# A change to a kernel

A Trainium2 kernel in raw Bass. Each change is traced through the code before it is run; then its result is given, and at the end why.

## The inputs

From the reference program:

~~~python
kernel_name = 'mk_prb_d1_jaxref_r8_8176f8'
_drawn_inputs = setup_inputs
def setup_inputs(seed: int=0):
    np.random.seed(seed)
    _w = jnp.asarray
    def _L0_attn_setup():
        import jax, jax.numpy as jnp
        import numpy as np
        B, S, D, H, DH = (4, 256, 128, 16, 64)
        SCALE = 1.0 / DH ** 0.5
        LN_EPS = 1e-05
        def _layer_norm(x, gamma, beta):
            mu = jnp.mean(x, axis=-1, keepdims=True)
            var = jnp.mean(jnp.square(x - mu), axis=-1, keepdims=True)
            return gamma * (x - mu) * jax.lax.rsqrt(var + LN_EPS) + beta
        key = jax.random.key(seed)
        ks = jax.random.split(key, 5)
        h = jax.random.normal(ks[0], (B, S, D), dtype=jnp.float32)
        Wq = SCALE * jax.random.normal(ks[1], (D, H * DH), dtype=jnp.float32)
        Wk = SCALE * jax.random.normal(ks[2], (D, H * DH), dtype=jnp.float32)
        Wv = SCALE * jax.random.normal(ks[3], (D, H * DH), dtype=jnp.float32)
        Wo = SCALE * jax.random.normal(ks[4], (H * DH, D), dtype=jnp.float32)
        gamma = jnp.ones((D,), dtype=jnp.float32)
        beta = jnp.zeros((D,), dtype=jnp.float32)
        return {'h': h, 'Wq': Wq, 'Wk': Wk, 'Wv': Wv, 'Wo': Wo, 'gamma': gamma, 'beta': beta}
    _L0_attn_in = _L0_attn_setup()
    def _L0_ffn_setup():
        import jax, jax.numpy as jnp
        import numpy as np
        D_MODEL, D_FF, N_EXPERTS, TOP_K = (128, 256, 8, 2)
        B, S = (2, 256)
        key = jax.random.key(seed)
        ks = jax.random.split(key, 6)
        sd = 1.0 / np.sqrt(D_MODEL)
        sf = 1.0 / np.sqrt(D_FF)
        return {'x': jax.random.normal(ks[0], (B, S, D_MODEL), jnp.float32), 'router_w': jax.random.normal(ks[1], (N_EXPERTS, D_MODEL), jnp.float32) * sd, 'gate_w': jax.random.normal(ks[2], (N_EXPERTS, D_MODEL, D_FF), jnp.float32) * sd, 'gate_b': jnp.zeros((N_EXPERTS, D_FF), jnp.float32), 'up_w': jax.random.normal(ks[3], (N_EXPERTS, D_MODEL, D_FF), jnp.float32) * sd, 'up_b': jnp.zeros((N_EXPERTS, D_FF), jnp.float32), 'down_w': jax.random.normal(ks[4], (N_EXPERTS, D_FF, D_MODEL), jnp.float32) * sf, 'down_b': jnp.zeros((N_EXPERTS, D_MODEL), jnp.float32)}
    _L0_ffn_in = _L0_ffn_setup()
    _d = {'L0_attn_h': _L0_attn_in['h'], 'L0_attn_Wq': _L0_attn_in['Wq'], 'L0_attn_Wk': _L0_attn_in['Wk'], 'L0_attn_Wv': _L0_attn_in['Wv'], 'L0_attn_Wo': _L0_attn_in['Wo'], 'L0_attn_gamma': _L0_attn_in['gamma'], 'L0_attn_beta': _L0_attn_in['beta'], 'L0_ffn_router_w': _L0_ffn_in['router_w'], 'L0_ffn_gate_w': _L0_ffn_in['gate_w'], 'L0_ffn_gate_b': _L0_ffn_in['gate_b'], 'L0_ffn_up_w': _L0_ffn_in['up_w'], 'L0_ffn_up_b': _L0_ffn_in['up_b'], 'L0_ffn_down_w': _L0_ffn_in['down_w'], 'L0_ffn_down_b': _L0_ffn_in['down_b']}
    _x0 = _d['L0_attn_h']
    _d['L0_attn_h'] = jax.random.normal(jax.random.fold_in(jax.random.key(seed), 1), (4, 512, 128), dtype=_x0.dtype)
    del _x0
    return _d
def setup_inputs(seed=0):
    import zlib
    import numpy as np
    out = dict(_drawn_inputs(seed))
    spreads = {'L0_attn_gamma': (1.0, 0.2),
     'L0_attn_beta': (0.0, 0.1),
     'L0_ffn_gate_b': (0.0, 0.339),
     'L0_ffn_up_b': (0.0, 0.336),
     'L0_ffn_down_b': (0.0, 0.1)}
    factors = {}
    for name, (base, spread) in spreads.items():
        noise = np.random.default_rng([zlib.crc32(name.encode()), seed]).standard_normal(out[name].shape)
        drawn = base * np.exp(spread * noise) if base else spread * noise
        out[name] = jnp.asarray(drawn.astype(out[name].dtype))
    for name, factor in factors.items():
        out[name] = (out[name] * factor).astype(out[name].dtype)
    return out
~~~

## The kernel

This version passes the check below.

~~~python
from contextlib import ExitStack
import concourse.bass as bass
from concourse import mybir
ALU = mybir.AluOpType
ACT = mybir.ActivationFunctionType
AX = mybir.AxisListType
F32 = mybir.dt.float32
F32R = mybir.dt.float32r
P = 128
B, S, D = 4, 512, 128
T = B * S
NT = T // P
TB = S // P
DH = 64
NP = 8
E = 8
F = 256
NF = F // P
EPS = 1e-5
SCALE = DH ** -0.5
def layer_kernel(nc: bass.Bass, x, wq, wk, wv, wo, gamma, beta, router_w,
                 gate_w, gate_b, up_w, up_b, down_w, down_b, out):
    xr = x.rearrange("b (t p) d -> p (b t) d", p=P)
    outr = out.rearrange("b (t p) d -> p (b t) d", p=P)
    with ExitStack() as ctx:
        def sb(stack, name, shape, dt=F32):
            return stack.enter_context(nc.sbuf_tensor(name, shape, dt))
        def sem(name):
            return ctx.enter_context(nc.semaphore(name))
        ident = sb(ctx, "ident", [P, P])
        ones = sb(ctx, "ones", [P, P])
        x_in = sb(ctx, "x_in", [P, NT, D])
        xn = sb(ctx, "xn", [P, NT, D])
        xt_hi = sb(ctx, "xt_hi", [P, T], F32R)
        xt_lo = sb(ctx, "xt_lo", [P, T], F32R)
        gb = sb(ctx, "gb", [P, 2, D])
        logit = sb(ctx, "logit", [P, NT, E])
        biast = sb(ctx, "biast", [P, 2, E * NF])
        down_bias = sb(ctx, "down_bias", [E, D])
        small = sb(ctx, "small", [P, 8, NT])
        psum = ctx.enter_context(nc.psum_tensor("psum", [P, 8, 512], F32))
        prepare_phase(nc, ctx, sb, sem, psum, ident, ones, x_in, xn, xt_hi, xt_lo, gb, logit, biast,
                      down_bias, small, xr, wq, wk, wv, wo, gamma, beta, router_w, gate_b, up_b, down_b)
        experts_phase(nc, sb, sem, psum, ident, ones, x_in, xn, xt_hi, xt_lo, gb, logit, biast, down_bias,
                      small, gate_w, up_w, down_w, outr)
def prepare_phase(nc, ctx, sb, sem, psum, ident, ones, x_in, xn, xt_hi, xt_lo, gb, logit, biast,
                  down_bias, small, xr, wq, wk, wv, wo, gamma, beta, router_w, gate_b, up_b, down_b):
    with ExitStack() as att:
        wqk = sb(att, "wqk", [P, 2, NP * P])
        wo_sb = sb(att, "wo_sb", [P, NP, D])
        v_all = sb(att, "v_all", [P, NT, NP * P])
        wqk_hi = sb(att, "wqk_hi", [P, 2, P], F32R)
        wqk_lo = sb(att, "wqk_lo", [P, 2, P], F32R)
        x_loaded = [sem(f"x_loaded{b}") for b in range(B)]
        wv_loaded = sem("wv_loaded")
        rows_loaded = sem("rows_loaded")
        weights_loaded = sem("weights_loaded")
        const_made = sem("const_made")
        wv_split = sem("wv_split")
        stat_step = sem("stat_step")
        var_ready = sem("var_ready")
        root_ready = sem("root_ready")
        xn_ready = sem("xn_ready")
        xt_turned = sem("xt_turned")
        xt_copied = sem("xt_copied")
        xt_hi_ready = sem("xt_hi_ready")
        xt_lo_ready = sem("xt_lo_ready")
        rows_turned = sem("rows_turned")
        rows_kept = sem("rows_kept")
        logits_ready = sem("logits_ready")
        logits_kept = sem("logits_kept")
        v_ready = sem("v_ready")
        v_kept_act = sem("v_kept_act")
        v_kept_dve = sem("v_kept_dve")
        w_split = sem("w_split")
        with ExitStack() as prep:
            xt = sb(prep, "xt", [P, T])
            rwt = sb(prep, "rwt", [P, E])
            wv_in = sb(prep, "wv_in", [P, NP * P])
            wv_hi = sb(prep, "wv_hi", [P, NP * P], F32R)
            wv_lo = sb(prep, "wv_lo", [P, NP * P], F32R)
            rows = sb(prep, "rows", [P, 3, D])
            grow = sb(prep, "grow", [1, 2, D])
            stats = sb(prep, "stats", [P, NT, 6])
            mv = sb(prep, "mv", [P, NT, 2])
            block = prep.enter_context(nc.Block())
            bank_x, bank_v = 0, 4
            bias_rows, router_rows = rows[0:2 * E * NF, 0, :], rows[0:E, 1, :]
            @block.sync
            def _(sp):
                for b in range(B):
                    sp.dma_start(x_in[:, TB * b:TB * b + TB, :], xr[:, TB * b:TB * b + TB, :])\
                      .then_inc(x_loaded[b], 16)
                sp.dma_start(wv_in[:, :], wv).then_inc(wv_loaded, 16)
                sp.dma_start(wqk[:, 0, :], wq).then_inc(weights_loaded, 16)
                sp.dma_start(wqk[:, 1, :], wk).then_inc(weights_loaded, 16)
                sp.dma_start(wo_sb[:, :, :], wo.rearrange("(n f) d -> f n d", f=P)).then_inc(weights_loaded, 16)
            @block.gpsimd
            def _(pool):
                pool.memset(ident[:, :], 0.0).then_inc(const_made, 1)
                pool.memset(ones[:, :], 1.0).then_inc(const_made, 1)
                pool.wait_ge(const_made, 2)
                pool.affine_select(out=ident[:, :], in_=ident[:, :], compare_op=ALU.not_equal, fill=1.0,
                                   base=0, pattern=[[-1, P]], channel_multiplier=1).then_inc(const_made, 1)
                pool.wait_ge(wv_loaded, 16)
                pool.tensor_copy(wv_hi[:, :], wv_in[:, :]).then_inc(wv_split, 1)
                pool.wait_ge(wv_split, 1)
                pool.tensor_tensor(wv_lo[:, :], wv_in[:, :], wv_hi[:, :].bitcast(F32), ALU.subtract)\
                    .then_inc(wv_split, 1)
            @block.scalar
            def _(act):
                act.dma_start(rows[0:E * NF, 0, :], gate_b.rearrange("e (c p) -> (e c) p", p=P))\
                   .then_inc(rows_loaded, 16)
                act.dma_start(rows[E * NF:2 * E * NF, 0, :], up_b.rearrange("e (c p) -> (e c) p", p=P))\
                   .then_inc(rows_loaded, 16)
                act.dma_start(router_rows, router_w).then_inc(rows_loaded, 16)
                act.dma_start(grow[:, 0, :], gamma.rearrange("(a n) -> a n", a=1)).then_inc(rows_loaded, 16)
                act.dma_start(grow[:, 1, :], beta.rearrange("(a n) -> a n", a=1)).then_inc(rows_loaded, 16)
                act.dma_start(down_bias[:, :], down_b).then_inc(rows_loaded, 16)
                for b in range(B):
                    act.wait_ge(var_ready, b + 1)
                    act.activation(small[:, 1, TB * b:TB * b + TB], small[:, 0, TB * b:TB * b + TB], ACT.Sqrt)\
                       .then_inc(root_ready, 1)
                for b in range(B):
                    act.wait_ge(xt_turned, b + 1)
                    act.activation(xt_hi[:, S * b:S * b + S], psum[:, bank_x + b, :], ACT.Copy)\
                       .then_inc(xt_hi_ready, 1)
                    act.activation(xt[:, S * b:S * b + S], psum[:, bank_x + b, :], ACT.Copy)\
                       .then_inc(xt_copied, 1)
                for t in range(NT):
                    act.wait_ge(v_ready, 2 * t + 1)
                    act.activation(v_all[:, t, 0:512], psum[:, bank_v + 2 * (t % 2), :], ACT.Copy)\
                       .then_inc(v_kept_act, 1)
            @block.vector
            def _(dve):
                step = 0
                for b in range(B):
                    g = slice(TB * b, TB * b + TB)
                    dve.wait_ge(x_loaded[b], 16)
                    for t in range(TB * b, TB * b + TB):
                        dve.bn_stats(stats[:, t, :], x_in[:, t, :]).then_inc(stat_step, 1)
                    step += TB
                    dve.wait_ge(stat_step, step)
                    for t in range(TB * b, TB * b + TB):
                        dve.bn_aggr(mv[:, t, :], stats[:, t, :]).then_inc(stat_step, 1)
                    step += TB
                    dve.wait_ge(stat_step, step)
                    dve.tensor_scalar(small[:, 0, g], mv[:, g, 1], EPS, None, ALU.add).then_inc(var_ready, 1)
                for b in range(B):
                    g = slice(TB * b, TB * b + TB)
                    dve.wait_ge(root_ready, b + 1)
                    step = reciprocal_root(dve, small, g, stat_step, step)
                    for t in range(TB * b, TB * b + TB):
                        dve.tensor_scalar(xn[:, t, :], x_in[:, t, :], mv[:, t, 0:1], small[:, 2, t:t + 1],
                                          ALU.subtract, ALU.mult).then_inc(xn_ready, 1)
                dve.wait_ge(weights_loaded, 48)
                dve.tensor_copy(wqk_hi[:, :, :], wqk[:, :, 0:P]).then_inc(w_split, 1)
                dve.wait_ge(w_split, 1)
                dve.tensor_tensor(wqk_lo[:, :, :], wqk[:, :, 0:P], wqk_hi[:, :, :].bitcast(F32), ALU.subtract)\
                   .then_inc(w_split, 1)
                for b in range(B):
                    dve.wait_ge(xt_hi_ready, b + 1)
                    dve.wait_ge(xt_copied, b + 1)
                    dve.tensor_tensor(xt_lo[:, S * b:S * b + S], psum[:, bank_x + b, :],
                                      xt_hi[:, S * b:S * b + S].bitcast(F32), ALU.subtract)\
                       .then_inc(xt_lo_ready, 1)
                dve.wait_ge(rows_turned, 1)
                dve.tensor_copy(biast[:, :, :].rearrange("p a n -> p (a n)"), psum[:, bank_x, 0:2 * E * NF])\
                   .then_inc(rows_kept, 1)
                dve.tensor_copy(rwt[:, :], psum[:, bank_x, 64:64 + E]).then_inc(rows_kept, 1)
                dve.tensor_copy(gb[:, :, :].rearrange("p a n -> p (a n)"), psum[:, bank_x, 128:128 + 2 * D])\
                   .then_inc(rows_kept, 1)
                for t in range(NT):
                    dve.wait_ge(v_ready, 2 * t + 2)
                    dve.tensor_copy(v_all[:, t, 512:1024], psum[:, bank_v + 1 + 2 * (t % 2), :])\
                       .then_inc(v_kept_dve, 1)
                dve.wait_ge(logits_ready, 1)
                dve.tensor_copy(logit[:, :, :].rearrange("p t e -> p (t e)"), psum[:, bank_x, 0:NT * E])\
                   .then_inc(logits_kept, 1)
            @block.tensor
            def _(pe):
                pe.wait_ge(const_made, 3)
                for b in range(B):
                    for k in range(TB):
                        pe.wait_ge(xn_ready, TB * b + k + 1)
                        mm = pe.transpose(psum[:, bank_x + b, P * k:P * k + P], xn[:, TB * b + k, :], ident[:, :])
                    mm.then_inc(xt_turned, 1)
                pe.wait_ge(rows_loaded, 96)
                pe.wait_ge(xt_lo_ready, 1)
                n = 2 * E * NF
                pe.transpose(psum[:, bank_x, 0:n], bias_rows, ident[0:n, 0:n])
                pe.transpose(psum[:, bank_x, 64:64 + E], router_rows, ident[0:E, 0:E])
                for a in range(2):
                    mm = pe.matmul(psum[:, bank_x, 128 + D * a:128 + D * a + D], ones[0:1, :], grow[:, a, :],
                                   start=True, stop=True)
                mm.then_inc(rows_turned, 1)
                pe.wait_ge(wv_split, 2)
                for t in range(NT):
                    pe.wait_ge(xt_lo_ready, t // TB + 1)
                    for half in range(2):
                        if t >= 2:
                            pe.wait_ge((v_kept_act, v_kept_dve)[half], t - 1)
                        bank = psum[:, bank_v + half + 2 * (t % 2), :]
                        cols, tok = slice(512 * half, 512 * half + 512), slice(P * t, P * t + P)
                        pe.matmul(bank, xt_hi[:, tok], wv_hi[:, cols], start=True, stop=False)
                        pe.matmul(bank, xt_hi[:, tok], wv_lo[:, cols], start=False, stop=False)
                        pe.matmul(bank, xt_lo[:, tok], wv_hi[:, cols], start=False, stop=True).then_inc(v_ready, 1)
                pe.wait_ge(rows_kept, 3)
                for t in range(NT):
                    mm = pe.matmul(psum[:, bank_x, E * t:E * t + E], xt[:, P * t:P * t + P], rwt[:, :],
                                   start=True, stop=True)
                mm.then_inc(logits_ready, 1)
        attention_phase(nc, att, sb, sem, psum, ident, ones, xn, xt_hi, xt_lo, wqk, wo_sb, v_all,
                        wqk_hi, wqk_lo, w_split)
def reciprocal_root(dve, small, g, stat_step, step):
    dve.reciprocal(small[:, 2, g], small[:, 1, g]).then_inc(stat_step, 1)
    dve.wait_ge(stat_step, step + 1)
    dve.tensor_tensor(small[:, 3, g], small[:, 2, g], small[:, 2, g], ALU.mult).then_inc(stat_step, 1)
    dve.wait_ge(stat_step, step + 2)
    dve.tensor_tensor(small[:, 3, g], small[:, 3, g], small[:, 0, g], ALU.mult).then_inc(stat_step, 1)
    dve.wait_ge(stat_step, step + 3)
    dve.tensor_scalar(small[:, 3, g], small[:, 3, g], -0.5, 1.5, ALU.mult, ALU.add).then_inc(stat_step, 1)
    dve.wait_ge(stat_step, step + 4)
    dve.tensor_tensor(small[:, 2, g], small[:, 2, g], small[:, 3, g], ALU.mult).then_inc(stat_step, 1)
    dve.wait_ge(stat_step, step + 5)
    return step + 5
def attention_phase(nc, att, sb, sem, psum, ident, ones, xn, xt_hi, xt_lo, wqk, wo_sb, v_all,
                    wqk_hi, wqk_lo, w_split):
    k_stack = sb(att, "k_stack", [P, 2, 2, S], F32R)
    q_stack = sb(att, "q_stack", [P, 2, 2, S], F32R)
    k_ones = sb(att, "k_ones", [DH + 2, 2, 2, S], F32R)
    q_max = sb(att, "q_max", [DH + 2, 2, 2, S], F32R)
    v_pair = sb(att, "v_pair", [P, 2, TB, P])
    probs = sb(att, "probs", [P, 2, TB, 2, S])
    psums = sb(att, "psums", [P, 3, 2, S])
    o_norm = sb(att, "o_norm", [P, S])
    inv_den = sb(att, "inv_den", [P, S])
    guess = sb(att, "guess", [P, S])
    o_raw = sb(att, "o_raw", [P, 2, S])
    share = sb(att, "share", [P, S])
    q_top = sb(att, "q_top", [P, 2, 2 * TB])
    neg = sb(att, "neg", [2 * TB, 2, 2, P], F32R)
    sc_bank, mx_bank = 0, 4
    q_bank, k_bank = mx_bank, mx_bank + 1
    o_psum = psum[:, 6, :]
    den_psum = psum[:, 7, :]
    turned = psum[0:2 * TB, q_bank, 0:P]
    ones_set = sem("ones_set")
    qk_ready = sem("qk_ready")
    hi_ready = sem("hi_ready")
    copied = [sem(f"copied{par}") for par in range(2)]
    o_copied = sem("o_copied")
    lo_ready = sem("lo_ready")
    top_scores = sem("top_scores")
    top_ready = sem("top_ready")
    top_turned = sem("top_turned")
    neg_ready = sem("neg_ready")
    max_rows = sem("max_rows")
    scores_ready = sem("scores_ready")
    probs_ready = sem("probs_ready")
    v_copied = [sem(f"v_copied{par}") for par in range(2)]
    part_sums = sem("part_sums")
    sums_ready = sem("sums_ready")
    pv_done = sem("pv_done")
    den_ready = sem("den_ready")
    log_ready = sem("log_ready")
    guess_ready = sem("guess_ready")
    inv_ready = sem("inv_ready")
    o_ready = sem("o_ready")
    wo_ready = sem("wo_ready")
    share_copied = sem("share_copied")
    added = sem("added")
    LAST = NP * B - 1
    def after(pair, b, n):
        return not isinstance(pair, int) or 4 * pair + b >= n
    def walk(eng, unit):
        for b in range(B):
            unit(0, b, 2)
        with eng.Fori(1, NP - 1) as pair:
            for b in range(B):
                unit(pair, b, 2)
        for b in range(B):
            unit(NP - 1, b, min(2, B - 1 - b))
    def following(pair, b, by=1):
        return (pair, b + by) if b + by < B else (pair + 1, b + by - B)
    def preceding(pair, b, by=1):
        return (pair, b - by) if b >= by else (pair - 1, b - by + B)
    with ExitStack() as run:
        block = run.enter_context(nc.Block())
        @block.tensor
        def _(pe):
            def project(pair, b):
                u, tok = 4 * pair + b, slice(S * b, S * b + S)
                pe.wait_ge(w_split, 2 * (pair + 1))
                for which, bank in ((1, k_bank), (0, q_bank)):
                    o = psum[:, bank, :]
                    if which == 0 and after(pair, b, 2):
                        pe.wait_ge(neg_ready, 2 * u)
                    elif which == 0 and after(pair, b, 1):
                        pe.wait_ge(neg_ready, 2)
                    pe.matmul(o, wqk_hi[:, which, :], xt_hi[:, tok], start=True, stop=False)
                    pe.matmul(o, wqk_lo[:, which, :], xt_hi[:, tok], start=False, stop=False)
                    pe.matmul(o, wqk_hi[:, which, :], xt_lo[:, tok], start=False, stop=True).then_inc(qk_ready, 1)
            def scores_for_max(pair, b, js):
                u, par = 4 * pair + b, b % 2
                for j in js:
                    h, qt = j // TB, j % TB
                    if j == 0:
                        pe.wait_ge(lo_ready, 4 * u + 4)
                    if j >= 2:
                        pe.wait_ge(top_ready, 8 * u + j - 1)
                    pe.matmul(psum[:, mx_bank + j % 2, :], q_stack[0:DH, par, h, P * qt:P * qt + P],
                              k_ones[0:DH, par, h, :], start=True, stop=True).then_inc(top_scores, 1)
            def turn_max(pair, b):
                u, par = 4 * pair + b, b % 2
                pe.wait_ge(top_ready, 8 * u + 8)
                pe.transpose(turned, q_top[:, par, :], ident[:, :]).then_inc(top_turned, 1)
            def scores_stacked(u, par, kt):
                for h in range(2):
                    pe.matmul(psum[:, sc_bank + 2 * (kt % 2) + h, :], k_stack[:, par, h, P * kt:P * kt + P],
                              q_stack[:, par, h, :], start=True, stop=False)
            def scores_rest(u, par, kt):
                for h in range(2):
                    mm = pe.matmul(psum[:, sc_bank + 2 * (kt % 2) + h, :], k_ones[:, par, h, P * kt:P * kt + P],
                                   q_max[:, par, h, :], start=False, stop=True)
                mm.then_inc(scores_ready, 1)
            def values(u, par, kt):
                for h in range(2):
                    mm = pe.matmul(o_psum[DH * h:DH * h + DH, :], v_pair[:, par, kt, DH * h:DH * h + DH],
                                   probs[:, par, kt, h, :], start=(kt == 0), stop=(kt == TB - 1))
                if kt == TB - 1:
                    mm.then_inc(pv_done, 1)
            def denominators(u, u_par):
                pe.wait_ge(sums_ready, u + 1)
                for h in range(2):
                    mm = pe.matmul(den_psum[DH * h:DH * h + DH, :], ones[:, 0:DH], psums[:, u_par, h, :],
                                   start=True, stop=True)
                mm.then_inc(den_ready, 1)
            def output_share(pair, b):
                u, par = 4 * pair + b, b % 2
                pe.wait_ge(o_ready, u + 1)
                for t in range(TB):
                    mm = pe.matmul(o_psum[:, P * t:P * t + P], o_norm[:, P * t:P * t + P],
                                   wo_sb[:, pair, :], start=True, stop=True)
                mm.then_inc(wo_ready, 1)
            def unit(pair, b, left):
                u, par = 4 * pair + b, b % 2
                pe.wait_ge(copied[par], 16 * (u - par) + 32)
                scores_stacked(u, par, 0)
                scores_stacked(u, par, 1)
                pe.wait_ge(max_rows, 32 * u + 32)
                scores_rest(u, par, 0)
                scores_rest(u, par, 1)
                if after(pair, b, 1):
                    pe.wait_ge(o_copied, u)
                if after(pair, b, 2):
                    output_share(*preceding(pair, b, 2))
                if left:
                    scores_for_max(*following(pair, b), range(0, 2))
                if after(pair, b, 1):
                    denominators(u - 1, 1 - par)
                if left:
                    scores_for_max(*following(pair, b), range(2, 3))
                pe.wait_ge(probs_ready, 4 * u + 1)
                scores_stacked(u, par, 2)
                scores_rest(u, par, 2)
                if left:
                    scores_for_max(*following(pair, b), range(3, 5))
                pe.wait_ge(probs_ready, 4 * u + 2)
                scores_stacked(u, par, 3)
                scores_rest(u, par, 3)
                if left:
                    scores_for_max(*following(pair, b), range(5, 6))
                pe.wait_ge(v_copied[par], 8 * (u - par) + 16)
                if after(pair, b, 2):
                    pe.wait_ge(share_copied, u - 1)
                values(u, par, 0)
                if left:
                    scores_for_max(*following(pair, b), range(6, 8))
                values(u, par, 1)
                pe.wait_ge(probs_ready, 4 * u + 3)
                values(u, par, 2)
                if left:
                    turn_max(*following(pair, b))
                pe.wait_ge(probs_ready, 4 * u + 4)
                values(u, par, 3)
                if left > 1:
                    project(*following(pair, b, 2))
            project(0, 0)
            scores_for_max(0, 0, range(8))
            turn_max(0, 0)
            project(0, 1)
            walk(pe, unit)
            pe.wait_ge(o_copied, LAST + 1)
            output_share(NP - 1, B - 2)
            denominators(LAST, 1)
            pe.wait_ge(share_copied, LAST)
            output_share(NP - 1, B - 1)
        @block.scalar
        def _(act):
            def upper(pair, b):
                u, par = 4 * pair + b, b % 2
                act.wait_ge(qk_ready, 2 * u + 1)
                for h in range(2):
                    act.activation(k_ones[0:DH, par, h, :], psum[DH * h:DH * h + DH, k_bank, :], ACT.Copy)\
                       .then_inc(hi_ready, 1)
                act.wait_ge(qk_ready, 2 * u + 2)
                for h in range(2):
                    act.activation(q_stack[0:DH, par, h, :], psum[DH * h:DH * h + DH, q_bank, :], ACT.Copy)\
                       .then_inc(hi_ready, 1)
            def copy_output(u, par):
                act.wait_ge(pv_done, u + 1)
                act.activation(o_raw[:, par, :], o_psum, ACT.Copy).then_inc(o_copied, 1)
            def guess_inverse(u):
                act.wait_ge(den_ready, u + 1)
                act.activation(guess[:, :], den_psum, ACT.Ln).then_inc(log_ready, 1)
                act.wait_ge(log_ready, u + 1)
                act.activation(guess[:, :], guess[:, :], ACT.Exp, scale=-1.0).then_inc(guess_ready, 1)
            def copy_share(u, first):
                act.wait_ge(wo_ready, u + 1)
                if not first:
                    act.wait_ge(added, u)
                act.activation(share[:, :], o_psum, ACT.Copy).then_inc(share_copied, 1)
            def exponent(u, par, kt):
                act.wait_ge(scores_ready, 4 * u + kt + 1)
                act.activation(probs[:, par, kt, :, :], psum[:, sc_bank + 2 * (kt % 2):sc_bank + 2 * (kt % 2) + 2, :],
                               ACT.Exp, scale=SCALE).then_inc(probs_ready, 1)
            def unit(pair, b, left):
                u, par = 4 * pair + b, b % 2
                if after(pair, b, 2):
                    act.wait_ge(sums_ready, u - 1)
                exponent(u, par, 0)
                exponent(u, par, 1)
                if after(pair, b, 2):
                    copy_share(u - 2, not after(pair, b, 3))
                if after(pair, b, 1):
                    guess_inverse(u - 1)
                exponent(u, par, 2)
                exponent(u, par, 3)
                copy_output(u, par)
                if left > 1:
                    upper(*following(pair, b, 2))
            act.preload_act_table_set("natural_log_exp_and_others")
            upper(0, 0)
            upper(0, 1)
            walk(act, unit)
            copy_share(LAST - 1, False)
            guess_inverse(LAST)
            copy_share(LAST, False)
        @block.vector
        def _(dve):
            def lower(pair, b):
                u, par = 4 * pair + b, b % 2
                for h in range(2):
                    dve.wait_ge(hi_ready, 4 * u + h + 1)
                    dve.tensor_tensor(k_stack[DH:P, par, h, :], psum[DH * h:DH * h + DH, k_bank, :],
                                      k_ones[0:DH, par, h, :].bitcast(F32), ALU.subtract).then_inc(lo_ready, 1)
                for h in range(2):
                    dve.wait_ge(hi_ready, 4 * u + h + 3)
                    dve.tensor_tensor(q_max[0:DH, par, h, :], psum[DH * h:DH * h + DH, q_bank, :],
                                      q_stack[0:DH, par, h, :].bitcast(F32), ALU.subtract).then_inc(lo_ready, 1)
            def maxima(pair, b, js):
                u, par = 4 * pair + b, b % 2
                for j in js:
                    dve.wait_ge(top_scores, 8 * u + j + 1)
                    dve.tensor_reduce(q_top[:, par, j:j + 1], psum[:, mx_bank + j % 2, :], AX.X, ALU.max)\
                       .then_inc(top_ready, 1)
            def negate(pair, b):
                u, par = 4 * pair + b, b % 2
                dve.wait_ge(top_turned, u + 1)
                dve.tensor_scalar(neg[:, par, 0, :], turned, -1.0, None, ALU.mult).then_inc(neg_ready, 1)
                dve.wait_ge(neg_ready, 2 * u + 1)
                dve.scalar_tensor_tensor(out=neg[:, par, 1, :], in0=turned, scalar=-1.0,
                                         in1=neg[:, par, 0, :].bitcast(F32), op0=ALU.mult, op1=ALU.subtract)\
                   .then_inc(neg_ready, 1)
            def invert(u):
                dve.wait_ge(guess_ready, u + 1)
                dve.tensor_tensor(inv_den[:, :], den_psum, guess[:, :], ALU.mult).then_inc(inv_ready, 1)
                dve.wait_ge(inv_ready, 2 * u + 1)
                dve.scalar_tensor_tensor(out=inv_den[:, :], in0=inv_den[:, :], scalar=2.0, in1=guess[:, :],
                                         op0=ALU.subtract, op1=ALU.mult).then_inc(inv_ready, 1)
            def split_weights(pair, u):
                dve.wait_ge(qk_ready, 2 * u + 2)
                src = wqk[:, :, bass.ds(pair * P, P)]
                dve.tensor_copy(wqk_hi[:, :, :], src).then_inc(w_split, 1)
                dve.wait_ge(w_split, 2 * pair + 1)
                dve.tensor_tensor(wqk_lo[:, :, :], src, wqk_hi[:, :, :].bitcast(F32), ALU.subtract)\
                   .then_inc(w_split, 1)
            def unit(pair, b, left):
                u = 4 * pair + b
                if left:
                    maxima(*following(pair, b), range(8))
                    negate(*following(pair, b))
                if after(pair, b, 1):
                    invert(u - 1)
                if left > 1:
                    lower(*following(pair, b, 2))
                if b == 1 and not (isinstance(pair, int) and pair == NP - 1):
                    split_weights(pair + 1, u + 2)
            dve.memset(k_ones[DH:DH + 2, :, :, :].rearrange("r a h s -> r (a h s)").bitcast(F32), 1.0)\
               .then_inc(ones_set, 1)
            lower(0, 0)
            maxima(0, 0, range(8))
            dve.wait_ge(ones_set, 1)
            negate(0, 0)
            lower(0, 1)
            walk(dve, unit)
            invert(LAST)
        @block.gpsimd
        def _(pool):
            def normalise(u, par):
                pool.wait_ge(o_copied, u + 1)
                pool.wait_ge(inv_ready, 2 * u + 2)
                pool.tensor_tensor(o_norm[:, :], o_raw[:, par, :], inv_den[:, :], ALU.mult).then_inc(o_ready, 1)
            def add_share(u, b, first):
                pool.wait_ge(share_copied, u + 1)
                if not first:
                    pool.wait_ge(added, u)
                total = xn[:, TB * b:TB * b + TB, :].rearrange("p t d -> p (t d)")
                pool.tensor_tensor(total, total, share[:, :], ALU.subtract).then_inc(added, 1)
            def unit(pair, b, left):
                u, par = 4 * pair + b, b % 2
                if after(pair, b, 2):
                    add_share(u - 2, (b + 2) % B, not after(pair, b, 3))
                pool.wait_ge(probs_ready, 4 * u + 2)
                if after(pair, b, 1):
                    pool.wait_ge(sums_ready, u)
                pool.tensor_tensor(psums[:, par, :, :], probs[:, par, 0, :, :], probs[:, par, 1, :, :], ALU.add)\
                    .then_inc(part_sums, 1)
                pool.wait_ge(probs_ready, 4 * u + 4)
                pool.tensor_tensor(psums[:, 2, :, :], probs[:, par, 2, :, :], probs[:, par, 3, :, :], ALU.add)\
                    .then_inc(part_sums, 1)
                pool.wait_ge(part_sums, 2 * u + 2)
                pool.tensor_tensor(psums[:, par, :, :], psums[:, par, :, :], psums[:, 2, :, :], ALU.add)\
                    .then_inc(sums_ready, 1)
                if after(pair, b, 1):
                    normalise(u - 1, 1 - par)
            walk(pool, unit)
            add_share(LAST - 1, B - 2, False)
            normalise(LAST, 1)
            add_share(LAST, B - 1, False)
        @block.sync
        def _(sp):
            def move_max(pair, b):
                u, par = 4 * pair + b, b % 2
                for part in range(2):
                    sp.wait_ge(neg_ready, 2 * u + part + 1)
                    row = q_max[DH + part:DH + part + 1, par, :, :].rearrange("r h (t q) -> r (h t) q", q=P)
                    sp.dma_start(row.bitcast(F32), neg[:, par, part, :].bitcast(F32)).then_inc(max_rows, 16)
            def copy_upper(pair, b):
                u, par = 4 * pair + b, b % 2
                sp.wait_ge(hi_ready, 4 * u + 2)
                sp.dma_start(k_stack[0:DH, par, :, :].bitcast(F32), k_ones[0:DH, par, :, :].bitcast(F32))\
                  .then_inc(copied[par], 16)
                sp.wait_ge(hi_ready, 4 * u + 4)
                sp.dma_start(q_stack[DH:P, par, :, :].bitcast(F32), q_stack[0:DH, par, :, :].bitcast(F32))\
                  .then_inc(copied[par], 16)
            def copy_v(pair, b):
                sp.dma_start(v_pair[:, b % 2, :, :], v_all[:, TB * b:TB * b + TB, bass.ds(pair * P, P)])\
                  .then_inc(v_copied[b % 2], 16)
            def unit(pair, b, left):
                if left and after(pair, b, 1):
                    sp.wait_ge(pv_done, 4 * pair + b)
                    copy_v(*following(pair, b))
                if left:
                    move_max(*following(pair, b))
                if left > 1:
                    copy_upper(*following(pair, b, 2))
            copy_upper(0, 0)
            copy_v(0, 0)
            copy_v(0, 1)
            move_max(0, 0)
            copy_upper(0, 1)
            walk(sp, unit)
def experts_phase(nc, sb, sem, psum, ident, ones, x_in, xn, xt_hi, xt_lo, gb, logit, biast, down_bias,
                  small, gate_w, up_w, down_w, outr):
    with ExitStack() as st:
        w_in = sb(st, "w_in", [P, 2, 2, F])
        w_hi = sb(st, "w_hi", [P, 2, 2, F], F32R)
        w_lo = sb(st, "w_lo", [P, 2, 2, F], F32R)
        wd = sb(st, "wd", [P, 2, NF, D])
        gated = sb(st, "gated", [P, 2, S])
        hid = sb(st, "hid", [P, 2, NF, S])
        bias_now = sb(st, "bias_now", [P, 2, 2, NF])
        y = sb(st, "y", [P, NT, D])
        prob = sb(st, "prob", [P, NT, E])
        rank = sb(st, "rank", [P, NT, E])
        above = sb(st, "above", [P, NT, E])
        probt = sb(st, "probt", [E, T])
        stats = sb(st, "stats2", [P, NT, 6])
        mv = sb(st, "mv2", [P, NT, 2])
        norm = sb(st, "norm", [P, NT, D])
        w_loaded = [sem(f"w_loaded{par}") for par in range(2)]
        w_parted = sem("w_parted")
        shifted = sem("shifted")
        exp_ready = sem("exp_ready")
        route_step = sem("route_step")
        prob_ready = sem("prob_ready")
        probt_turned = sem("probt_turned")
        probt_kept = sem("probt_kept")
        bias_set = sem("bias_set")
        bias_ready = sem("bias_ready")
        bias_kept = sem("bias_kept")
        gate_ready = sem("gate_ready")
        silu_ready = sem("silu_ready")
        hid_ready = sem("hid_ready")
        down_ready = sem("down_ready")
        y_added = sem("y_added")
        base_step = sem("base_step")
        base_var = sem("base_var")
        base_root = sem("base_root")
        out_ready = sem("out_ready")
        stored = sem("stored")
        gate_bank, down_bank = 0, 4
        block = st.enter_context(nc.Block())
        def experts(eng, expert):
            with eng.Fori(0, E // 2) as twice:
                for par in range(2):
                    expert(2 * twice + par, par)
        @block.sync
        def _(sp):
            def expert(e, par):
                sp.dma_start(w_in[:, par, 0, :], gate_w[bass.ds(e, 1), :, :].rearrange("e d f -> d (e f)"))\
                  .then_inc(w_loaded[par], 16)
                sp.dma_start(w_in[:, par, 1, :], up_w[bass.ds(e, 1), :, :].rearrange("e d f -> d (e f)"))\
                  .then_inc(w_loaded[par], 16)
                sp.dma_start(wd[:, par, :, :], down_w[bass.ds(e, 1), :, :].rearrange("e (c p) d -> p (e c) d", p=P))\
                  .then_inc(w_loaded[par], 16)
            expert(0, 0)
            expert(1, 1)
            with sp.Fori(1, E // 2) as twice:
                for par in range(2):
                    e = 2 * twice + par
                    sp.wait_ge(w_parted, 2 * e - 2)
                    sp.wait_ge(down_ready, 4 * e - 4)
                    expert(e, par)
            for b in range(B):
                sp.wait_ge(out_ready, b + 1)
                sp.dma_start(outr[:, TB * b:TB * b + TB, :], norm[:, TB * b:TB * b + TB, :]).then_inc(stored, 16)
            sp.wait_ge(stored, 16 * B)
        @block.gpsimd
        def _(pool):
            def split(twice, par, first):
                e = 2 * twice + par
                pool.wait_ge(w_loaded[par], 48 * twice + 48)
                if not first:
                    pool.wait_ge(gate_ready, 8 * e - 8)
                pool.tensor_tensor(w_hi[:, par, :, :], w_in[:, par, :, :],
                                   ones[:, 0:1].unsqueeze(2).to_broadcast([P, 2, F]), ALU.mult)\
                    .then_inc(w_parted, 1)
                pool.wait_ge(w_parted, 2 * e + 1)
                pool.tensor_tensor(w_lo[:, par, :, :], w_in[:, par, :, :], w_hi[:, par, :, :].bitcast(F32),
                                   ALU.subtract).then_inc(w_parted, 1)
            split(0, 0, True)
            split(0, 1, True)
            with pool.Fori(1, E // 2) as twice:
                for par in range(2):
                    split(twice, par, False)
        @block.tensor
        def _(pe):
            def gate_up(e, par, blk, c, first):
                step = 8 * e + 2 * blk + c
                if first and blk == 0:
                    pass
                else:
                    pe.wait_ge(hid_ready, step - 1)
                tok, f = slice(S * blk, S * blk + S), slice(P * c, P * c + P)
                for which in range(2):
                    o = psum[:, gate_bank + 2 * c + which, :]
                    pe.matmul(o, w_hi[:, par, which, f], xt_hi[:, tok], start=True, stop=False)
                    pe.matmul(o, w_lo[:, par, which, f], xt_hi[:, tok], start=False, stop=False)
                    mm = pe.matmul(o, w_hi[:, par, which, f], xt_lo[:, tok], start=False, stop=True)
                mm.then_inc(gate_ready, 1)
            def down(e, par, blk, first):
                n = 4 * e + blk
                pe.wait_ge(hid_ready, 2 * n + 2)
                if not (first and blk < 2):
                    pe.wait_ge(y_added, 4 * n - 4)
                for t in range(TB):
                    for c in range(NF):
                        mm = pe.matmul(psum[:, down_bank + blk % 2, P * t:P * t + P],
                                       hid[:, blk % 2, c, P * t:P * t + P], wd[:, par, c, :],
                                       start=(c == 0), stop=(c == NF - 1))
                mm.then_inc(down_ready, 1)
            def expert(e, par, first):
                pe.wait_ge(w_parted, 2 * e + 2)
                for blk in range(B):
                    for c in range(NF):
                        gate_up(e, par, blk, c, first)
                    if blk:
                        down(e, par, blk - 1, first)
                    elif not first:
                        down(e - 1, 1 - par, B - 1, False)
            expert(0, 0, True)
            pe.wait_ge(prob_ready, 1)
            for b in range(B):
                bank = 6 + b % 2
                if b >= 2:
                    pe.wait_ge(probt_kept, b - 1)
                for k in range(TB):
                    mm = pe.transpose(psum[0:E, bank, P * k:P * k + P], prob[:, TB * b + k, :], ident[:, :])
                mm.then_inc(probt_turned, 1)
            for b in range(B):
                bank = 6 + b % 2
                pe.wait_ge(probt_kept, B)
                if b >= 2:
                    pe.wait_ge(bias_kept, b - 1)
                for k in range(TB):
                    t = TB * b + k
                    mm = pe.matmul(psum[:, bank, P * k:P * k + P], probt[:, P * t:P * t + P], down_bias[:, :],
                                   start=True, stop=True)
                mm.then_inc(bias_ready, 1)
            expert(1, 1, False)
            with pe.Fori(1, E // 2) as twice:
                for par in range(2):
                    expert(2 * twice + par, par, False)
            down(E - 1, 1, B - 1, False)
        @block.scalar
        def _(act):
            act.wait_ge(base_var, 1)
            act.activation(small[:, 1, :], small[:, 0, :], ACT.Sqrt).then_inc(base_root, 1)
            act.wait_ge(shifted, 1)
            act.activation(prob[:, :, :], logit[:, :, :], ACT.Exp).then_inc(exp_ready, 1)
            def expert(e, par):
                act.wait_ge(bias_set, e + 1)
                for blk in range(B):
                    for c in range(NF):
                        step = 8 * e + 2 * blk + c
                        act.wait_ge(gate_ready, step + 1)
                        if not (isinstance(e, int) and e == 0 and blk == 0):
                            act.wait_ge(hid_ready, step - 1)
                        act.activation(gated[:, c, :], psum[:, gate_bank + 2 * c, :], ACT.Silu,
                                       bias=bias_now[:, par, 0, c:c + 1])\
                           .then_inc(silu_ready, 1)
            expert(0, 0)
            expert(1, 1)
            with act.Fori(1, E // 2) as twice:
                for par in range(2):
                    expert(2 * twice + par, par)
        @block.vector
        def _(dve):
            done = 0
            for t in range(NT):
                dve.bn_stats(stats[:, t, :], xn[:, t, :]).then_inc(base_step, 1)
            done += NT
            dve.wait_ge(base_step, done)
            for t in range(NT):
                dve.bn_aggr(mv[:, t, :], stats[:, t, :]).then_inc(base_step, 1)
            done += NT
            dve.wait_ge(base_step, done)
            dve.tensor_scalar(small[:, 0, :], mv[:, :, 1], EPS, None, ALU.add).then_inc(base_var, 1)
            n = 0
            dve.tensor_reduce(small[:, 4, :], logit[:, :, :], AX.X, ALU.max).then_inc(route_step, 1)
            n += 1
            dve.wait_ge(route_step, n)
            top = small[:, 4, :].unsqueeze(2).to_broadcast([P, NT, E])
            dve.tensor_tensor(logit[:, :, :], logit[:, :, :], top, ALU.subtract).then_inc(shifted, 1)
            dve.wait_ge(exp_ready, 1)
            dve.tensor_reduce(small[:, 5, :], prob[:, :, :], AX.X, ALU.add).then_inc(route_step, 1)
            n += 1
            dve.wait_ge(route_step, n)
            dve.reciprocal(small[:, 6, :], small[:, 5, :]).then_inc(route_step, 1)
            n += 1
            dve.wait_ge(route_step, n)
            inv = small[:, 6, :].unsqueeze(2).to_broadcast([P, NT, E])
            dve.tensor_tensor(prob[:, :, :], prob[:, :, :], inv, ALU.mult).then_inc(route_step, 1)
            dve.memset(rank[:, :, :], 0.0).then_inc(route_step, 1)
            n += 2
            dve.wait_ge(route_step, n)
            for k in range(E):
                for lo, hi, op in ((0, k + 1, ALU.is_gt), (k + 1, E, ALU.is_ge)):
                    if hi > lo:
                        other = prob[:, :, k:k + 1].to_broadcast([P, NT, hi - lo])
                        dve.tensor_tensor(above[:, :, lo:hi], other, prob[:, :, lo:hi], op).then_inc(route_step, 1)
                        n += 1
                dve.wait_ge(route_step, n)
                dve.tensor_tensor(rank[:, :, :], rank[:, :, :], above[:, :, :], ALU.add).then_inc(route_step, 1)
                n += 1
                dve.wait_ge(route_step, n)
            dve.scalar_tensor_tensor(out=prob[:, :, :], in0=rank[:, :, :], scalar=2.0, in1=prob[:, :, :],
                                     op0=ALU.is_lt, op1=ALU.mult).then_inc(route_step, 1)
            n += 1
            dve.wait_ge(route_step, n)
            dve.tensor_reduce(small[:, 5, :], prob[:, :, :], AX.X, ALU.add).then_inc(route_step, 1)
            n += 1
            dve.wait_ge(route_step, n)
            dve.tensor_scalar(small[:, 5, :], small[:, 5, :], 1e-9, None, ALU.add).then_inc(route_step, 1)
            n += 1
            dve.wait_ge(route_step, n)
            dve.reciprocal(small[:, 6, :], small[:, 5, :]).then_inc(route_step, 1)
            n += 1
            dve.wait_ge(route_step, n)
            dve.tensor_tensor(prob[:, :, :], prob[:, :, :], inv, ALU.mult).then_inc(prob_ready, 1)
            dve.wait_ge(base_root, 1)
            done = reciprocal_root(dve, small, slice(0, NT), base_step, done)
            flat = slice(0, NT)
            for t in range(NT):
                dve.tensor_scalar(norm[:, t, :], xn[:, t, :], mv[:, t, 0:1], small[:, 2, t:t + 1],
                                  ALU.subtract, ALU.mult).then_inc(base_step, 1)
            done += NT
            dve.wait_ge(base_step, done)
            gam = gb[:, 0:1, :].to_broadcast([P, NT, D])
            bet = gb[:, 1:2, :].to_broadcast([P, NT, D])
            for a, b2, op in ((norm[:, flat, :], gam, ALU.mult), (norm[:, flat, :], bet, ALU.add),
                              (norm[:, flat, :], x_in[:, flat, :], ALU.add)):
                dve.tensor_tensor(norm[:, :, :], a, b2, op).then_inc(base_step, 1)
                done += 1
                dve.wait_ge(base_step, done)
            def set_bias(e, par):
                if not isinstance(e, int) or e:
                    dve.wait_ge(silu_ready, 8 * e)
                dve.tensor_scalar(bias_now[:, par, :, :], biast[:, :, bass.ds(NF * e, NF)], 0.0, None, ALU.add)\
                   .then_inc(bias_set, 1)
                dve.wait_ge(bias_set, e + 1)
            def multiply(e, par, blk, c):
                step = 8 * e + 2 * blk + c
                dve.wait_ge(silu_ready, step + 1)
                if not (isinstance(e, int) and e == 0 and blk < 2):
                    dve.wait_ge(down_ready, 4 * e + blk - 1)
                dve.scalar_tensor_tensor(out=hid[:, blk % 2, c, :], in0=psum[:, gate_bank + 2 * c + 1, :],
                                         scalar=bias_now[:, par, 1, c:c + 1], in1=gated[:, c, :], op0=ALU.add, op1=ALU.mult)\
                   .then_inc(hid_ready, 1)
            def add_expert(e, blk, zero=False):
                n = 4 * e + blk
                dve.wait_ge(down_ready, n + 1)
                for k in range(TB):
                    t = TB * blk + k
                    if not zero:
                        dve.wait_ge(y_added, 4 * n + k - 15)
                    dve.scalar_tensor_tensor(out=y[:, t, :], in0=psum[:, down_bank + blk % 2, P * k:P * k + P],
                                             scalar=prob[:, t, bass.ds(e, 1)], in1=y[:, t, :],
                                             op0=ALU.mult, op1=ALU.add).then_inc(y_added, 1)
            def expert(e, par, first):
                set_bias(e, par)
                for blk in range(B):
                    for c in range(NF):
                        multiply(e, par, blk, c)
                    if blk:
                        add_expert(e, blk - 1, first)
                    elif not first:
                        add_expert(e - 1, B - 1, isinstance(e, int) and e == 1)
            set_bias(0, 0)
            for blk in range(2):
                for c in range(NF):
                    multiply(0, 0, blk, c)
            dve.memset(y[:, :, :], 0.0).then_inc(base_step, 1)
            done += 1
            dve.wait_ge(base_step, done)
            add_expert(0, 0, True)
            for blk in range(2, B):
                for c in range(NF):
                    multiply(0, 0, blk, c)
                add_expert(0, blk - 1, True)
            for b in range(B):
                dve.wait_ge(probt_turned, b + 1)
                dve.tensor_copy(probt[:, S * b:S * b + S], psum[0:E, 6 + b % 2, :]).then_inc(probt_kept, 1)
            for b in range(B):
                dve.wait_ge(bias_ready, b + 1)
                part = norm[:, TB * b:TB * b + TB, :].rearrange("p t d -> p (t d)")
                dve.tensor_tensor(part, psum[:, 6 + b % 2, :], part, ALU.add).then_inc(bias_kept, 1)
            expert(1, 1, False)
            with dve.Fori(1, E // 2) as twice:
                for par in range(2):
                    expert(2 * twice + par, par, False)
            add_expert(E - 1, B - 1)
            dve.wait_ge(bias_kept, B)
            for b in range(B):
                g = slice(TB * b, TB * b + TB)
                dve.wait_ge(y_added, 4 * (4 * (E - 1) + b) + TB)
                dve.tensor_tensor(norm[:, g, :], norm[:, g, :], y[:, g, :], ALU.add).then_inc(out_ready, 1)
_INS = ['L0_attn_h', 'L0_attn_Wq', 'L0_attn_Wk', 'L0_attn_Wv', 'L0_attn_Wo', 'L0_attn_gamma', 'L0_attn_beta',
        'L0_ffn_router_w', 'L0_ffn_gate_w', 'L0_ffn_gate_b', 'L0_ffn_up_w', 'L0_ffn_up_b', 'L0_ffn_down_w',
        'L0_ffn_down_b']
_OUTS = [((4, 512, 128), 'float32')]
def kernel(**inputs):
    import numpy as _np
    import concourse.bacc as _bacc
    from concourse import mybir as _mybir
    from concourse.bass_utils import run_bass_kernel_spmd as _run
    nc = _bacc.Bacc("TRN2", target_bir_lowering=False, num_devices=1)
    arrays, args = {}, []
    for name in _INS:
        a = _np.ascontiguousarray(inputs[name])
        arrays[f"in_{name}_dram"] = a
        args.append(nc.dram_tensor(f"in_{name}_dram", a.shape, _mybir.dt.from_np(a.dtype), kind="ExternalInput").ap())
    for i, (shape, dtype) in enumerate(_OUTS):
        dt = _mybir.dt.from_np(_np.dtype(dtype))
        args.append(nc.dram_tensor(f"out_{i}_dram", shape, dt, kind="ExternalOutput").ap())
    layer_kernel(nc, *args)
    r = _run(nc, [arrays], core_ids=[0])
    got = tuple(r.results[0][f"out_{i}_dram"] for i in range(len(_OUTS)))
    return got[0]
~~~

## The check

Each version is built for the chip and then run in the instruction-level simulator with its race detector on. The run must end, and the outputs must be finite and agree with the reference within bounds. A version can fail by a data race, a semaphore race, a deadlock, NaN or inf, wrong values, a read of memory that it has not written, or a refusal by the build. The simulator fills memory that was never written with NaN and refuses most reads of bytes that still belong to an earlier tile. The race detector takes semaphore waits and drains, with what follows from them, as order. Queue order serves between TensorE's matmuls and transposes, except in the row-tile case below; on another engine it does not order a compute instruction's write after an earlier compute instruction's read, whatever the distance. It also counts as data races, when nothing orders them, two engines on one PSUM bank and 32-partition quadrant, reads included; two matmuls from different row tiles of one tiling mode into one bank and quadrant; and two Pool instructions in which different Q7 cores both read or both write the same 16 partitions, the cores being counted from each operand's start partition. A wait on an engine's compute instruction covers its earlier compute instructions. Most reads of SBUF or PSUM bytes last written under another tensor's name are refused, padding included.

## Change 1, to the kernel above

~~~diff
--- before.py
+++ after.py
@@ -348,19 +348,19 @@
                 pe.wait_ge(copied[par], 16 * (u - par) + 32)
                 scores_stacked(u, par, 0)
                 scores_stacked(u, par, 1)
+                if after(pair, b, 1):
+                    denominators(u - 1, 1 - par)
                 pe.wait_ge(max_rows, 32 * u + 32)
                 scores_rest(u, par, 0)
                 scores_rest(u, par, 1)
+                if left:
+                    scores_for_max(*following(pair, b), range(0, 1))
                 if after(pair, b, 1):
                     pe.wait_ge(o_copied, u)
                 if after(pair, b, 2):
                     output_share(*preceding(pair, b, 2))
                 if left:
-                    scores_for_max(*following(pair, b), range(0, 2))
-                if after(pair, b, 1):
-                    denominators(u - 1, 1 - par)
-                if left:
-                    scores_for_max(*following(pair, b), range(2, 3))
+                    scores_for_max(*following(pair, b), range(1, 3))
                 pe.wait_ge(probs_ready, 4 * u + 1)
                 scores_stacked(u, par, 2)
                 scores_rest(u, par, 2)
~~~

### Trace

1. The hunk, all in the PE `unit`, in order:
   - `denominators(u - 1, 1 - par)` is issued before the `max_rows` wait. It touches PSUM bank 7 (`den_psum`), `psums`, `sums_ready` and `den_ready`.
   - `scores_for_max(..., range(0, 1))` is issued before the `o_copied` wait. It touches bank 4, `lo_ready` and `top_scores`.
   - `output_share` keeps its place but now follows both.
   - The last max call becomes `range(1, 3)`, touching banks 5 and 4 and `top_ready`.

2. Counts. Per unit the max calls were 0-1, 2, 3-4, 5, 6-7. They are now 0, 1-2, 3-4, 5, 6-7. `top_scores` still rises by 8 in the order j = 0..7, and `den_ready` by 1 per unit. The thresholds `8 * u + j + 1` and `u + 1` keep their meaning.

3. Does the early j = 0 matmul overwrite bank 4 while it is in use? In unit 2 it works for unit 3 and waits `lo_ready` at 4*3+4 = 16. The last increment of `lower(3)` follows DVE's reads of `q_bank`, and each `lower` waits `hi_ready`, which covers ACT's reads of that bank. `turned` for unit 2 lies in bank 4 too, but `negate(2)` precedes `lower(3)` on DVE. The bank is free. The j = 1 write to bank 5 follows the same wait, and j = 2 waits `top_ready` at 25, the maximum of j = 0.

4. Does either move close a cycle? In unit 1, `denominators(0)` waits `sums_ready` 1, which needs `probs_ready` 4 and nothing from PE unit 1. In unit 2 it waits `sums_ready` 2. Pool unit 1 needs `probs_ready` 8, produced from PE unit 1 scores. In a middle trip, u = 10, it waits `sums_ready` 10. Pool unit 9 starts with `add_share(7)`, which needs `output_share(7)` from PE unit 9, already issued. For j = 0, `lo_ready` 4*11+4 = 48 needs DVE unit 9 past `invert(8)`, hence `guess_ready` 9 from ACT unit 9, which needs `den_ready` 9 from PE unit 9. All lie earlier, so no cycle appears.

5. Is `psums` safe for the early denominators? PE reads `psums[:, 1 - par]` after `sums_ready` u. Pool next writes that half in unit u+1, after `probs_ready` 4(u+1)+2. Those exponents need scores from PE unit u+1, behind these matmuls. This holds.

6. Who still reads bank 7 when it is rewritten? Each `denominators` uses `start=True` and overwrites all of `den_psum`. The readers are ACT (`ACT.Ln` in `guess_inverse`) and DVE (`dve.tensor_tensor(inv_den[:, :], den_psum, guess[:, :], ALU.mult)` in `invert`). In unit 2, `denominators(1)` overwrites denominators of unit 0, read by `guess_inverse(0)` in ACT unit 1 and `invert(0)` in DVE unit 1.

7. ACT side. `guess_inverse(0)` stands between exponents 1 and 2 of unit 1. PE waited `probs_ready` 8 at the end of unit 1, which covers the `Ln` read.

8. DVE side. DVE unit 1 runs `maxima(2)`, `negate(2)`, `invert(0)`, `lower(3)`, then `split_weights(1, 3)`. The PE waits ahead of the new position are:
   - `project(3)` waits `neg_ready` 6, the end of `negate(2)`, one step before `invert(0)`. Its `w_split` 2 is the preparation split.
   - `copied[0]` reaches 64 through `copy_upper(2)`, behind `hi_ready` 12, from ACT unit 0.
   - `sums_ready` 2 comes from Pool unit 1. `normalise(0)`, which waits `inv_ready` 2, is issued after that sum.
   
   None covers `invert(0)`.

9. Which waits did so before? `output_share(0)` waited `o_ready` 1, hence `normalise(0)`, hence `inv_ready` 2. The j = 0 call waited `lo_ready` 16, after `invert(0)` on DVE. Both now follow `denominators(1)`. Even the `max_rows` wait, also passed over, would stop at `negate(2)`.

10. Middle trip u = 10: `invert(8)` follows `negate(10)`, while PE holds `neg_ready` 22 and `sums_ready` 10. The gap is the same. At the last unit, 31, `invert(29)` in DVE unit 30 stands after `negate(31)`, and PE unit 30 has no `project`, so even less is known. The tail `denominators(31, 1)` follows `output_share(30)`, whose `o_ready` 31 covers `invert(30)`.

11. Forecast. From unit 2 on, a PE write and a DVE read meet on bank 7, all quadrants, with no order between them. The Trainium skill's PSUM page requires semaphore guarding by bank and quadrant, reads included. Wrong reciprocals could follow on some schedules, but the missing order is there on every one and is met first. The max-score move and the counts hold.

Verdict before the run: it fails with a data race (chance of passing: 4 in 100).

### Result

The version failed with a data race.

~~~text
PsumBankConflict: PSUM bank conflict (core 0): PE WRITE(psum) and the earlier DVE READ(psum) both use PSUM bank 7, partitions 0-31, and nothing orders them: the earlier instruction is DVE instruction #142 and engine PE is only synchronized with DVE instructions through #141.
Prior Instruction I-1967 : DVE TensorTensor wait:S[guess_ready]>=1 out=[dt.float32@inv_den_set:[[512, 128], [1, 512]]] in=[dt.float32@psum_set+3584:[[4096, 128], [1, 512]], dt.float32@guess_set:[[512, 128], [1, 512]]] op=AluOpType.mult  update:S[inv_ready]++1
Current Instruction I-668 :  PE Matmult wait:S[sums_ready]>=2 out=[dt.float32@psum_set+3584:[[4096, 64], [1, 512]]] in=[dt.float32@psums_set+1024:[[3072, 128], [1, 512]], dt.float32@ones_set:[[128, 128], [1, 64]]] start_tensor_calc=True stop_tensor_calc=True tile_size=(128, 64) tile_position=(0, 0) 
~~~

## Trying a fix

Step 8 found this: DVE #142 is the `den_psum` read in `invert(0)`, and the PE write at `sums_ready` 2 is `denominators(1)`; PE knows DVE only through #141. A repair must make the moved call wait for `invert(u - 2)`, from unit 2 on.

~~~diff
--- before.py
+++ after.py
@@ -350,4 +350,6 @@
                 scores_stacked(u, par, 1)
                 if after(pair, b, 1):
+                    if after(pair, b, 2):
+                        pe.wait_ge(inv_ready, 2 * u - 2)
                     denominators(u - 1, 1 - par)
                 pe.wait_ge(max_rows, 32 * u + 32)
~~~

After `invert(u - 2)`, `inv_ready` is 2(u - 1), so the wait covers the read, in middle trips and unit 31 too. That `invert` needs PE work only up to unit u - 1, so no cycle closes. The next increment, in `invert(u - 1)`, needs these denominators and thus follows the wait. Both moves stay, and the tail is already ordered by `o_ready`. The remaining risk is a hidden order loss around the early j = 0 matmul. Chance of passing: 93 in 100.

The patched version passed the check.

The pass confirms that the wait supplies the missing order; the patched version was not run on a chip. It cures the fault and keeps both moves. The value `2 * u - 2` also waits for the second instruction of `invert(u - 2)`, which reads no PSUM; `2 * u - 3` would do for bank 7. The scores that PE issues after it now wait for that inversion too. Alternatively, up to unit 30 the denominators could follow the j = 0 call, behind its `lo_ready` wait. Unit 31 makes no such call, so there `denominators(30)` would still need a wait that covers `invert(29)`.

## Why change 1 failed

Engines must be ordered by PSUM bank and quadrant, as the check and the Trainium skill's PSUM page both require. Before the change, `o_ready` and `lo_ready` waits ahead of the denominators gave that order indirectly. That page says a chip raises `PSUM_COLLISION`, with wrong data for the reader, when accesses overlap. Even without overlap, an early overwrite gives `invert(0)` the wrong unit's denominators. The harm depends on timing and was not run.

The trace in hindsight. The forecast was right. Step 8 decided it: it listed PE waits ahead of the moved call and found `neg_ready` 6 as the furthest DVE point, one instruction short of `invert(0)`. Its list is not complete, since it leaves out earlier waits such as `top_ready` 24 in `turn_max(2)`, but none of those reaches further on DVE. Step 9 named the two lost protections correctly; `lo_ready` 16 and `o_ready` 1 both recount.

The failing run confirms the unit 2 pair. It does not test the middle and last trips of step 10. The patched version keeps the early j = 0 matmul and the early denominators, and its pass supports steps 3 to 5.

To carry over. When a matmul that writes a PSUM bank is moved earlier, list each earlier read or write of that bank and its quadrants by another engine, whatever the columns, and find a wait still ahead of the matmul that reaches that access, directly or through other engines.
